# A change to a kernel

A Trainium2 kernel in Tile. Each change is traced through the code before it is run; then its result is given, and at the end why.

## The reference

~~~python
import numpy as np
import jax
import jax.numpy as jnp
def _softmax(x, axis=-1):
    return jax.nn.softmax(x, axis=axis)
def _gelu(x):
    return jax.nn.gelu(x, approximate=True)
def _silu(x):
    return jax.nn.silu(x)
def _sigmoid(x):
    return jax.nn.sigmoid(x)
def _layernorm(x, axis=-1, eps=1e-05):
    m = jnp.mean(x, axis=axis, keepdims=True)
    v = jnp.var(x, axis=axis, keepdims=True)
    return (x - m) / jnp.sqrt(v + eps)
def _scatter_add(tgt, idx, src, axis=0):
    return tgt.at[idx].add(src)
def _segment_sum(src, seg, n):
    return jax.ops.segment_sum(src, seg, n)
kernel_name = 'mk_xattn_seq_d1_seqx_r2_34e14f'
def setup_inputs(seed: int=0):
    np.random.seed(seed)
    _w = jnp.asarray
    def _rec_inputs():
        import jax
        import jax.numpy as jnp
        _rk = jax.random.key(seed)
        x = -0.0003929 + 0.9999 * jax.random.normal(jax.random.fold_in(_rk, 1), (8, 512, 1024), jnp.float32)
        _lenS = 512 - jax.random.randint(jax.random.fold_in(_rk, 7), (8,), 0, max(1, 512 // 4) + 1, jnp.int32)
        _lenS2 = 512 - jax.random.randint(jax.random.fold_in(_rk, 8), (8,), 0, max(1, 512 // 4) + 1, jnp.int32)
        _ctx_2048P = jax.random.normal(jax.random.fold_in(_rk, 11), (8, 16, 1024), jnp.float32)
        _ctx_2048c = jax.random.dirichlet(jax.random.fold_in(_rk, 511), 0.3 * jnp.ones((16,), jnp.float32), (8, 512))
        _ctx_2048t = jnp.einsum('bsk,bkd->bsd', _ctx_2048c, _ctx_2048P)
        _ctx_2048t = _ctx_2048t * jax.lax.rsqrt(jnp.mean(jnp.square(_ctx_2048t)) + 1e-12) * 0.953939
        ctx_2048 = -8.57375e-05 + 0.999917 * (_ctx_2048t + 0.3 * jax.random.normal(jax.random.fold_in(_rk, 611), (8, 512, 1024), jnp.float32))
        _validS = jnp.arange(512)[None, :] < _lenS[:, None]
        _validS2 = jnp.arange(512)[None, :] < _lenS2[:, None]
        _causal = jnp.tril(jnp.ones((512, 512), dtype=bool))
        mask_BxS2_bf1 = jnp.ones((8, 512), dtype=bool)
        return (x, ctx_2048, mask_BxS2_bf1)
    x, ctx_2048, mask_BxS2_bf1 = _rec_inputs()
    def _L0_xattn_setup():
        import jax, jax.numpy as jnp
        import numpy as np
        HIDDEN = 1024
        HEADS = 16
        HEAD_DIM = HIDDEN // HEADS
        LN_EPS = 1e-05
        GATE_INIT = 0.5
        def _layer_norm(x, gamma, beta):
            mu = jnp.mean(x, axis=-1, keepdims=True)
            var = jnp.mean(jnp.square(x - mu), axis=-1, keepdims=True)
            return (x - mu) * jax.lax.rsqrt(var + LN_EPS) * gamma + beta
        key = jax.random.key(seed)
        ks = jax.random.split(key, 8)
        B, T_TEXT, T_AUDIO = (4, 1024, 750)
        s = 0.02
        return {'hidden_states': jax.random.normal(ks[0], (B, T_TEXT, HIDDEN), jnp.float32), 'audio_kv': jax.random.normal(ks[1], (B, T_AUDIO, HIDDEN), jnp.float32), 'audio_attention_mask': jnp.ones((B, T_AUDIO), dtype=bool), 'Wq': jax.random.normal(ks[2], (HIDDEN, HIDDEN), jnp.float32) * s, 'Wk': jax.random.normal(ks[3], (HIDDEN, HIDDEN), jnp.float32) * s, 'Wv': jax.random.normal(ks[4], (HIDDEN, HIDDEN), jnp.float32) * s, 'Wo': jax.random.normal(ks[5], (HIDDEN, HIDDEN), jnp.float32) * s, 'ln_gamma': jnp.ones((HIDDEN,), jnp.float32), 'ln_beta': jnp.zeros((HIDDEN,), jnp.float32), 'gate': jnp.array([GATE_INIT], jnp.float32)}
    _L0_xattn_all = _L0_xattn_setup()
    _L0_xattn_in = {k: v for k, v in _L0_xattn_all.items() if k in ('Wq', 'Wk', 'Wv', 'Wo', 'ln_gamma', 'ln_beta', 'gate')}
    del _L0_xattn_all
    return {'x': x, 'ctx_2048': ctx_2048, 'mask_BxS2_bf1': mask_BxS2_bf1, 'L0_xattn_Wq': _L0_xattn_in['Wq'], 'L0_xattn_Wk': _L0_xattn_in['Wk'], 'L0_xattn_Wv': _L0_xattn_in['Wv'], 'L0_xattn_Wo': _L0_xattn_in['Wo'], 'L0_xattn_ln_gamma': _L0_xattn_in['ln_gamma'], 'L0_xattn_ln_beta': _L0_xattn_in['ln_beta'], 'L0_xattn_gate': _L0_xattn_in['gate']}
def reference(x, ctx_2048, mask_BxS2_bf1, L0_xattn_Wq, L0_xattn_Wk, L0_xattn_Wv, L0_xattn_Wo, L0_xattn_ln_gamma, L0_xattn_ln_beta, L0_xattn_gate):
    import jax
    import jax.numpy as jnp
    def _L0_xattn_ref(hidden_states, audio_kv, audio_attention_mask, Wq, Wk, Wv, Wo, ln_gamma, ln_beta, gate):
        import jax, jax.numpy as jnp
        import numpy as np
        HIDDEN = 1024
        HEADS = 16
        HEAD_DIM = HIDDEN // HEADS
        LN_EPS = 1e-05
        GATE_INIT = 0.5
        def _layer_norm(x, gamma, beta):
            mu = jnp.mean(x, axis=-1, keepdims=True)
            var = jnp.mean(jnp.square(x - mu), axis=-1, keepdims=True)
            return (x - mu) * jax.lax.rsqrt(var + LN_EPS) * gamma + beta
        B, Tt, D = hidden_states.shape
        Ta = audio_kv.shape[1]
        scale = HEAD_DIM ** (-0.5)
        a = _layer_norm(audio_kv, ln_gamma, ln_beta)
        Q = (hidden_states @ Wq.T).reshape(B, Tt, HEADS, HEAD_DIM).transpose(0, 2, 1, 3)
        K = (a @ Wk.T).reshape(B, Ta, HEADS, HEAD_DIM).transpose(0, 2, 1, 3)
        V = (a @ Wv.T).reshape(B, Ta, HEADS, HEAD_DIM).transpose(0, 2, 1, 3)
        scores = jnp.einsum('bhtd,bhsd->bhts', Q, K) * scale
        mask = audio_attention_mask[:, None, None, :]
        scores = jnp.where(mask, scores, jnp.float32(-jnp.inf))
        attn = jax.nn.softmax(scores, axis=-1)
        out = jnp.einsum('bhts,bhsd->bhtd', attn, V)
        out = out.transpose(0, 2, 1, 3).reshape(B, Tt, D)
        out = out @ Wo.T
        return hidden_states + jnp.tanh(gate) * out
    x = _L0_xattn_ref(x, ctx_2048, mask_BxS2_bf1, L0_xattn_Wq, L0_xattn_Wk, L0_xattn_Wv, L0_xattn_Wo, L0_xattn_ln_gamma, L0_xattn_ln_beta, L0_xattn_gate)
    return x
_drawn_inputs = setup_inputs
def setup_inputs(seed=0):
    import zlib
    import numpy as np
    out = dict(_drawn_inputs(seed))
    spreads = {'L0_xattn_ln_gamma': (1.0, 0.6), 'L0_xattn_ln_beta': (0.0, 0.428)}
    factors = {'L0_xattn_Wq': 4.139, 'L0_xattn_Wk': 4.16}
    for name, (base, spread) in spreads.items():
        noise = np.random.default_rng([zlib.crc32(name.encode()), seed]).standard_normal(out[name].shape)
        drawn = base * np.exp(spread * noise) if base else spread * noise
        out[name] = jnp.asarray(drawn.astype(out[name].dtype))
    for name, factor in factors.items():
        out[name] = (out[name] * factor).astype(out[name].dtype)
    return out
~~~

## The kernel

This version passes the check below.

~~~python
from contextlib import ExitStack
import concourse.bass as bass
import concourse.tile as tile
from concourse import mybir
from concourse.masks import make_identity
from concourse._compat import with_exitstack
FP = mybir.dt.float32
FR = mybir.dt.float32r
U8 = mybir.dt.uint8
AF = mybir.ActivationFunctionType
ALU = mybir.AluOpType
PSUM = bass.MemoryType.PSUM
B, T, S, D, H = 8, 512, 512, 1024, 16
NC = D // 128
NP = H // 2
BIG = 3.0e38
ADD, SUB = ALU.add, ALU.subtract
ASIDE = {1: (ADD, ((0, 0), (1, 1))), 2: (ADD, ((1, 0), (1, 1))), 3: (None, ((0, 0),)), 4: (None, ((1, 1),)),
         5: (ADD, ((0, 0), (0, 1))), 6: (SUB, ((1, 0), (0, 0))), 7: (SUB, ((0, 1), (1, 1)))}
BSIDE = {1: (ADD, ((0, 0), (1, 1))), 2: (None, ((0, 0),)), 3: (SUB, ((0, 1), (1, 1))), 4: (SUB, ((1, 0), (0, 0))),
         5: (None, ((1, 1),)), 6: (ADD, ((0, 0), (0, 1))), 7: (ADD, ((1, 0), (1, 1)))}
ORDER = (1, 2, 5, 3, 6, 4, 7)
EARLY, LATE = ORDER[:4], ORDER[4:]
SPLIT = ((0, 0), (0, 1), (1, 0))
@with_exitstack
def tile_cross_attention(
    ctx: ExitStack,
    tc: tile.TileContext,
    x: bass.AP,
    xT: bass.AP,
    c: bass.AP,
    mask: bass.AP,
    wq: bass.AP,
    wk: bass.AP,
    wv: bass.AP,
    wo: bass.AP,
    gamma: bass.AP,
    beta: bass.AP,
    gate: bass.AP,
    out: bass.AP,
):
    nc = tc.nc
    const = ctx.enter_context(tc.tile_pool(name="const", bufs=1))
    wpool = ctx.enter_context(tc.tile_pool(name="w", bufs=8))
    wraw = ctx.enter_context(tc.tile_pool(name="wraw", bufs=3))
    ident = const.tile([128, 128], FP)
    make_identity(nc, ident)
    gam = const.tile([128, NC], FP)
    bet = const.tile([128, NC], FP)
    nc.sync.dma_start(out=gam, in_=gamma)
    nc.sync.dma_start(out=bet, in_=beta)
    tg = const.tile([128, 1], FP)
    nc.sync.dma_start(out=tg, in_=gate.partition_broadcast(128))
    nc.scalar.activation(tg, tg, AF.Tanh)
    neghalf = const.tile([128, 1], FP)
    nc.vector.memset(neghalf, -0.5)
    ad = [tc.dram_tile([128, NC, S], FP, name=f"ad{b}") for b in range(B)]
    kd = [[tc.dram_tile([64, 2, 2, S], FR, name=f"kd{b}_{p}") for p in range(NP)] for b in range(B)]
    vd = [tc.dram_tile([128, NP, 4, 256], FR, name=f"vd{b}") for b in range(B)]
    od = [tc.dram_tile([128, NP, T], FP, name=f"od{b}") for b in range(B)]
    def split(hi, lo, src, scale=None):
        if scale is None:
            nc.scalar.copy(hi, src)
            nc.vector.tensor_tensor(lo, src, hi, SUB)
        else:
            nc.scalar.mul(hi, src, scale)
            nc.vector.scalar_tensor_tensor(lo, src, scale, hi, ALU.mult, SUB)
    def raw_block(src, kb, ob, n):
        raw = wraw.tile([128, 512], FP, name="wr", tag="wr")
        nc.sync.dma_start(out=raw, in_=src[kb * 4 + n, :, bass.ts(ob, 512)])
        return raw
    def load_weight(src, scale):
        w = wpool.tile([128, 2, D], FR, name="w", tag="w")
        for h in range(2):
            raw = wraw.tile([128, 512], FP, name="wr", tag="wr")
            nc.sync.dma_start(out=raw, in_=src[:, bass.ts(h, 512)])
            split(w[:, 0, bass.ts(h, 512)], w[:, 1, bass.ts(h, 512)], raw, scale)
        return w
    def weight_side(pool, block, sign, blocks, half, eng):
        w = pool.tile([128, 2, 2, 512], FR, name="w", tag="w")
        for n in range(2):
            r = [block(kb, ob, half * 2 + n) for kb, ob in blocks]
            if len(r) == 2:
                t = wraw.tile([128, 512], FP, name="ws", tag="ws", bufs=2)
                eng.tensor_tensor(t, r[0], r[1], sign)
                r = [t]
            split(w[:, 0, n, :], w[:, 1, n, :], r[0])
        return w
    def data_side(pool, tmp, raw, m, eng):
        sign, blocks = ASIDE[m]
        r = [raw[:, kb * 4:kb * 4 + 4, bass.ts(sb, 128)] for sb, kb in blocks]
        if len(r) == 2:
            t = tmp.tile([128, 4, 128], FP, name="sa", tag="sa")
            eng.tensor_tensor(t, r[0], r[1], sign)
            r = [t]
        a = pool.tile([128, 2, 4, 128], FR, name="sw", tag="sw")
        split(a[:, 0], a[:, 1], r[0])
        return a
    def take(m, ps, t, new, emit):
        if m in (1, 2, 5):
            t[m] = new(m)
            nc.scalar.copy(t[m], ps)
            if m != 1:
                nc.gpsimd.tensor_tensor(t[1], t[1], t[m], SUB)
            return
        n, row, col = {3: (5, 0, 1), 6: (5, 1, 1), 4: (2, 1, 0), 7: (2, 0, 0)}[m]
        nc.vector.tensor_tensor(t[n], ps, t[n], ADD)
        emit(row, col, t[n])
        if m in (3, 4):
            nc.gpsimd.tensor_tensor(t[n], t[n], t[1], ADD)
    def products(b, ws, pools, raws, emit, weight=None, between=None):
        swp, tmp, tpool, psum, ahead = pools
        items = [(m, q) for m in ORDER for q in range(2)]
        sides, t = {}, [{}, {}]
        def build(k):
            if k < len(items):
                m, q = items[k]
                sides[k] = data_side(swp, tmp, raws[q], m, nc.vector if m == 1 else nc.gpsimd)
            if k == len(items) - 1:
                raws.clear()
        for k in range(ahead):
            build(k)
        for k, (m, q) in enumerate(items):
            if weight and q == 0:
                weight(m)
            ps = psum.tile([128, 512], FP, name="bank", tag="bank")
            a = sides.pop(k)
            for n in range(4):
                w = ws[m][n // 2]
                for e, (l, h) in enumerate(SPLIT):
                    nc.tensor.matmul(ps, a[:, l, n, :], w[:, h, n % 2, :],
                                     start=n == 0 and e == 0, stop=n == 3 and e == 2)
            build(k + ahead)
            if between:
                between(k)
            take(m, ps, t[q], lambda i: tpool.tile([128, 512], FP, name=f"m{i}", tag=f"m{i}"),
                 lambda row, col, src: emit(b, q, row, col, src))
    wvs, wks, wqs, wos = {}, {}, [], {}
    with ExitStack() as es:
        wx = es.enter_context(tc.tile_pool(name="wx", bufs=6))
        def pool_of(m):
            return wpool if m in EARLY else wx
        with ExitStack() as es1:
            cp = es1.enter_context(tc.tile_pool(name="ctx", bufs=2))
            rp = es1.enter_context(tc.tile_pool(name="ar", bufs=2))
            tmp = es1.enter_context(tc.tile_pool(name="sa", bufs=2))
            tpool = es1.enter_context(tc.tile_pool(name="t", bufs=2))
            vst = es1.enter_context(tc.tile_pool(name="vst", bufs=2))
            sm = es1.enter_context(tc.tile_pool(name="smA", bufs=4))
            ptr = es1.enter_context(tc.tile_pool(name="ptr", bufs=2, space=PSUM))
            psum = es1.enter_context(tc.tile_pool(name="pv", bufs=6, space=PSUM))
            raws = {}
            def normalise(b, st):
                q, h = divmod(st, 2)
                ct = cp.tile([128, D], FP, name="ct", tag="ct")
                nc.sync.dma_start(out=ct, in_=c[b, bass.ts(st, 128), :])
                stats = sm.tile([128, 2, 6], FP, name="st")
                nc.vector.bn_stats(stats[:, 0, :], ct[:, 0:512])
                nc.vector.bn_stats(stats[:, 1, :], ct[:, 512:1024])
                mv = sm.tile([128, 2], FP, name="mv")
                nc.vector.bn_aggr(mv, stats)
                rs = sm.tile([128, 2], FP, name="rs")
                nc.vector.tensor_scalar(rs[:, 0:1], mv[:, 0:1], -1.0, None, ALU.mult)
                nc.vector.tensor_scalar(rs[:, 1:2], mv[:, 1:2], 1e-5, None, ALU.add)
                nc.gpsimd.tensor_tensor(rs[:, 1:2], rs[:, 1:2], neghalf, ALU.pow)
                (nc.vector if b == 0 else nc.gpsimd).tensor_scalar(ct, ct, rs[:, 0:1], rs[:, 1:2], ADD, ALU.mult)
                if h == 0:
                    raws.setdefault(b, {})[q] = rp.tile([128, NC, 256], FP, name="ar", tag="ar")
                raw = raws[b][q]
                for g in range(2):
                    tp = ptr.tile([128, 4, 128], FP, name="tp", tag="tp")
                    for j in range(4):
                        nc.tensor.transpose(tp[:, j, :], ct[:, bass.ts(g * 4 + j, 128)], ident)
                    for j in range(4):
                        dc = g * 4 + j
                        dst = raw[:, dc, bass.ts(h, 128)]
                        if j == 0:
                            nc.vector.tensor_scalar(dst, tp[:, j, :], gam[:, dc:dc + 1], bet[:, dc:dc + 1],
                                                    ALU.mult, ADD)
                        else:
                            nc.scalar.activation(dst, tp[:, j, :], AF.Identity,
                                                 bias=bet[:, dc:dc + 1], scale=gam[:, dc:dc + 1])
                if h == 1:
                    nc.sync.dma_start(out=ad[b][:, :, bass.ts(q, 256)], in_=raw)
            def store_v(b, q, row, col, src):
                vs = vst.tile([128, 4, 4, 64], FR, name="vs", tag="vs")
                src = src.rearrange("p (q r e) -> p q r e", r=2, e=64)
                split(vs[:, :, 0:4:3, :], vs[:, :, 1:3, :], src)
                nc.sync.dma_start(out=vd[b][:, bass.ts(col, 4), q * 2 + row, :].bitcast(FP),
                                  in_=vs.rearrange("p q a e -> p q (a e)").bitcast(FP))
            for st in range(4):
                normalise(0, st)
            with ExitStack() as es2:
                swp = es2.enter_context(tc.tile_pool(name="sw0", bufs=3))
                rw = es2.enter_context(tc.tile_pool(name="rw", bufs=4))
                kept = {}
                def kept_block(kb, ob, n):
                    if (kb, ob, n) not in kept:
                        tag = {(0, 0): "r11", (1, 1): "r22"}.get((kb, ob), "r12")
                        r = rw.tile([128, 512], FP, name=tag, tag=tag)
                        nc.sync.dma_start(out=r, in_=wv[kb * 4 + n, :, bass.ts(ob, 512)])
                        kept[kb, ob, n] = r
                    return kept[kb, ob, n]
                def first_weight(m):
                    wvs[m] = [weight_side(pool_of(m), kept_block, *BSIDE[m], h, nc.vector) for h in range(2)]
                products(0, wvs, (swp, tmp, tpool, psum, 2), raws[0], store_v, first_weight)
            with ExitStack() as es2:
                swp = es2.enter_context(tc.tile_pool(name="sw", bufs=9))
                for st in range(4):
                    normalise(1, st)
                def between(b, k):
                    if b + 1 < B and k in (7, 9, 11, 13):
                        normalise(b + 1, (k - 7) // 2)
                    if b == B - 1 and k % 2 == 1:
                        m = ORDER[k // 2]
                        sign, blocks = ASIDE[m]
                        wks[m] = [weight_side(pool_of(m), lambda kb, ob, n: raw_block(wk, kb, ob, n), sign,
                                              [(kb, ob) for ob, kb in blocks], h, nc.gpsimd) for h in range(2)]
                for b in range(1, B):
                    products(b, wvs, (swp, tmp, tpool, psum, 7), raws[b], store_v,
                             between=lambda k: between(b, k))
        with ExitStack() as es1:
            rp = es1.enter_context(tc.tile_pool(name="kr", bufs=4))
            swp = es1.enter_context(tc.tile_pool(name="sk", bufs=6))
            tmp = es1.enter_context(tc.tile_pool(name="sb", bufs=2))
            tpool = es1.enter_context(tc.tile_pool(name="tk", bufs=4))
            kst = es1.enter_context(tc.tile_pool(name="kst", bufs=2))
            psum = es1.enter_context(tc.tile_pool(name="pk", bufs=8, space=PSUM))
            items = [(pb, m, n) for pb in range(B // 2) for m in ORDER for n in range(4)]
            kept, sides, AHEAD = {}, {}, 5
            def kept_block(pb, kb, sb, n):
                key = (pb, kb, sb, n)
                if key not in kept:
                    tag = {(0, 0): "r11", (1, 1): "r22"}.get((kb, sb), "r12")
                    r = rp.tile([128, S], FP, name=tag, tag=tag)
                    nc.sync.dma_start(out=r, in_=ad[2 * pb + sb][:, kb * 4 + n, :])
                    kept[key] = r
                return kept[key]
            def build(k):
                if k >= len(items):
                    return
                pb, m, n = items[k]
                sign, blocks = BSIDE[m]
                r = [kept_block(pb, kb, sb, n) for kb, sb in blocks]
                if len(r) == 2:
                    t = tmp.tile([128, S], FP, name="sb", tag="sb")
                    (nc.vector if m == 1 else nc.gpsimd).tensor_tensor(t, r[0], r[1], sign)
                    r = [t]
                a = swp.tile([128, 2, S], FR, name="sk", tag="sk")
                split(a[:, 0], a[:, 1], r[0])
                sides[k] = a
            def store_k(pb, hp, row, col, src):
                ks = kst.tile([128, 2, S], FR, name="ks", tag="ks")
                split(ks[:, 0, :], ks[:, 1, :], src)
                for j in range(2):
                    nc.sync.dma_start(out=kd[2 * pb + col][row * 4 + hp][:, j, :, :].bitcast(FP),
                                      in_=ks[bass.ts(j, 64), :, :].bitcast(FP))
            for k in range(AHEAD):
                build(k)
            for k, (pb, m, n) in enumerate(items):
                if n == 0:
                    banks = [psum.tile([128, S], FP, name="bank", tag="bank") for _ in range(4)]
                    if m == ORDER[0]:
                        t = [{} for _ in range(4)]
                a, w = sides.pop(k), wks[m][n // 2]
                for hp in range(4):
                    for e, (h, l) in enumerate(SPLIT):
                        nc.tensor.matmul(banks[hp], w[:, h, n % 2, bass.ts(hp, 128)], a[:, l],
                                         start=n == 0 and e == 0, stop=n == 3 and e == 2)
                build(k + AHEAD)
                if n == 3:
                    for hp in range(4):
                        take(m, banks[hp], t[hp], lambda i: tpool.tile([128, S], FP, name=f"k{i}", tag=f"k{i}"),
                             lambda row, col, src: store_k(pb, hp, row, col, src))
                    if pb == B // 2 - 1 and m in EARLY:
                        for i in range(2):
                            wqs.append(load_weight(wq[len(wqs)], -0.125))
    def output_weight(pool, m, half):
        return weight_side(pool, lambda kb, ob, n: raw_block(wo, kb, ob, n), *BSIDE[m], half, nc.gpsimd)
    with ExitStack() as es:
        ring = es.enter_context(tc.tile_pool(name="xT", bufs=12))
        kp = es.enter_context(tc.tile_pool(name="k", bufs=2))
        vp = es.enter_context(tc.tile_pool(name="v", bufs=2))
        mp = es.enter_context(tc.tile_pool(name="mask", bufs=2))
        qp = es.enter_context(tc.tile_pool(name="q", bufs=2))
        sp = es.enter_context(tc.tile_pool(name="s", bufs=2))
        pp = es.enter_context(tc.tile_pool(name="p", bufs=10))
        ptp = es.enter_context(tc.tile_pool(name="pt", bufs=3))
        op = es.enter_context(tc.tile_pool(name="o", bufs=2))
        sm = es.enter_context(tc.tile_pool(name="smB", bufs=8))
        pq = es.enter_context(tc.tile_pool(name="pq", bufs=2, space=PSUM))
        psp = es.enter_context(tc.tile_pool(name="psp", bufs=2, space=PSUM))
        ptt = es.enter_context(tc.tile_pool(name="ptt", bufs=2, space=PSUM))
        ppv = es.enter_context(tc.tile_pool(name="ppv", bufs=2, space=PSUM))
        NPAIR = B * NP
        xts = [[] for _ in range(B)]
        mbs, qs, kts, vts, ots, p4s, pts, pos, qps = {}, {}, {}, {}, {}, {}, {}, {}, {}
        def load_x(b, dc):
            xr = wraw.tile([128, T], FP, name="wr", tag="wr")
            nc.sync.dma_start(out=xr, in_=xT[b, dc])
            t = ring.tile([128, 2, T], FR, name="xt", tag="xt")
            nc.scalar.copy(t[:, 0, :], xr)
            nc.gpsimd.tensor_tensor(t[:, 1, :], xr, t[:, 0, :], ALU.subtract)
            xts[b].append(t)
        def load_mask(b):
            mu = mp.tile([128, S], U8, name="mu", tag="mu")
            nc.sync.dma_start(out=mu, in_=mask[b].partition_broadcast(128))
            mb = mp.tile([128, S], FP, name="mb", tag="mb")
            nc.gpsimd.tensor_scalar(mb, mu, -BIG, BIG, ALU.mult, ALU.add)
            nc.gpsimd.tensor_scalar(mb, mb, 1.0e6, 0.0, ALU.mult, ALU.add)
            mbs[b] = mb
        def load_kv(i):
            b, hp = divmod(i, NP)
            kt = kp.tile([128, 2, 2, S], FR, name="kt", tag="kt")
            for j in range(2):
                nc.gpsimd.dma_start(out=kt[bass.ts(j, 64)], in_=kd[b][hp])
            vt = vp.tile([128, 4, 2, 128], FR, name="vt", tag="vt")
            nc.gpsimd.dma_start(out=vt.rearrange("p c h e -> p c (h e)"), in_=vd[b][:, hp, :, :])
            kts[i], vts[i] = kt, vt
        def q_part(i, dc):
            b, hp = divmod(i, NP)
            w = wqs[hp].rearrange("p l (c o) -> p l c o", o=128)
            if dc == 0:
                qps[i] = pq.tile([128, 512], FP, name="psq", tag="psq")
            for n, (l, m) in enumerate(((0, 0), (0, 1), (1, 0))):
                nc.tensor.matmul(qps[i], w[:, l, dc, :], xts[b][dc][:, m, :],
                                 start=(dc == 0 and n == 0), stop=(dc == NC - 1 and n == 2))
            if dc == NC - 1:
                ps = qps.pop(i)
                q = qp.tile([128, 2, T], FR, name="q", tag="q")
                for j in range(2):
                    a, z = bass.ts(j, 64), bass.ts(1 - j, 64)
                    nc.scalar.copy(q[a, j, :], ps[a])
                    nc.vector.tensor_tensor(q[z, j, :], ps[a], q[a, j, :], ALU.subtract)
                qs[i] = q
                if b == B - 1:
                    m, h = EARLY[hp // 2], hp % 2
                    wos.setdefault(m, []).append(output_weight(wpool, m, h))
        def scores(g, tt):
            i, j = divmod(g, 2)
            ps = psp.tile([128, S], FP, name="pss", tag="pss")
            for l in range(2):
                nc.tensor.matmul(ps, qs[i][:, j, bass.ts(tt, 128)], kts[i][:, j, l, :], start=(l == 0), stop=(l == 1))
            sc = sp.tile([128, S], FP, name="sc", tag="sc")
            mn = sm.tile([128, 1], FP, name="mn", tag="mn")
            nc.vector.tensor_tensor_reduce(sc, ps, mbs[i // NP], 1.0, BIG, ALU.add, ALU.min, mn)
            p = pp.tile([128, S], FP, name="p", tag="p")
            ssum = sm.tile([128, 1], FP, name="ssum", tag="ssum")
            nc.scalar.activation(p, sc, AF.Exp, bias=mn, scale=-1.0, accum_out=ssum)
            rinv = sm.tile([128, 1], FP, name="rinv", tag="rinv")
            nc.vector.reciprocal(rinv, ssum)
            nc.gpsimd.tensor_scalar(p, p, rinv, 0.0, ALU.mult, ALU.add)
            p4s.setdefault(g, []).append(p)
        def transposes(g, st):
            tp = ptt.tile([128, T], FP, name="tp", tag="tp")
            for tt in range(4):
                nc.tensor.transpose(tp[:, bass.ts(tt, 128)], p4s[g][tt][:, bass.ts(st, 128)], ident)
            pt = ptp.tile([128, 2, T], FR, name="pt", tag="pt")
            nc.scalar.copy(pt[:, 0, :], tp)
            nc.vector.tensor_tensor(pt[:, 1, :], tp, pt[:, 0, :], ALU.subtract)
            pts[g, st] = pt
        def values(g, st):
            i, j = divmod(g, 2)
            if st == 0:
                pos[g] = ppv.tile([128, T], FP, name="po", tag="po")
            po, pt = pos[g], pts.pop((g, st))
            for l in range(2):
                nc.tensor.matmul(po, vts[i][:, st, j, :], pt[:, l, :],
                                 start=(st == 0 and l == 0), stop=(st == 3 and l == 1))
            if st == 3:
                if j == 0:
                    ots[i] = op.tile([128, T], FP, name="ot", tag="ot")
                a, z = bass.ts(j, 64), bass.ts(1 - j, 64)
                ol = op.tile([128, T], FP, name="ol", tag="ol")
                nc.scalar.copy(ol[a], po[z])
                nc.vector.tensor_tensor(ots[i][a], po[a], ol[a], ALU.add)
                if j == 1:
                    nc.sync.dma_start(out=od[i // NP][:, i % NP, :], in_=ots[i])
        LT, LV, LQ = 5, 6, 2
        for dc in range(NC):
            load_x(0, dc)
        load_mask(0)
        load_kv(0)
        for dc in range(NC):
            q_part(0, dc)
        load_kv(1)
        for dc in range(LQ):
            q_part(1, dc)
        for k in range(8 * NPAIR + LV):
            i, r = divmod(k, 8)
            b, hp = divmod(i, NP)
            if i < NPAIR:
                if r == 0 and 1 <= i < NPAIR - 1:
                    load_kv(i + 1)
                if b + 1 < B:
                    if r == 4 and hp == 3:
                        load_mask(b + 1)
                    if r == 2 and 2 <= hp <= 5:
                        load_x(b + 1, hp - 2)
                    if hp == 6 and r in (0, 2, 4, 6):
                        load_x(b + 1, 4 + r // 2)
                scores(*divmod(k, 4))
            if 0 <= k - LT < 8 * NPAIR:
                transposes(*divmod(k - LT, 4))
            if 0 <= k - LV:
                values(*divmod(k - LV, 4))
            n, dc = divmod(k + LQ, 8)
            if n + 1 < NPAIR:
                q_part(n + 1, dc)
    with ExitStack() as es:
        wx = es.enter_context(tc.tile_pool(name="wy", bufs=6))
        rp = es.enter_context(tc.tile_pool(name="or", bufs=2))
        swp = es.enter_context(tc.tile_pool(name="so", bufs=9))
        tmp = es.enter_context(tc.tile_pool(name="sc", bufs=2))
        tpool = es.enter_context(tc.tile_pool(name="u", bufs=2))
        xp = es.enter_context(tc.tile_pool(name="xres", bufs=4))
        yp = es.enter_context(tc.tile_pool(name="y", bufs=3))
        psum = es.enter_context(tc.tile_pool(name="py", bufs=8, space=PSUM))
        raws = {}
        def load_o(b, q):
            raws.setdefault(b, {})[q] = rp.tile([128, NC, 256], FP, name="or", tag="or")
            nc.sync.dma_start(out=raws[b][q], in_=od[b][:, :, bass.ts(q, 256)])
        def store_y(b, q, row, col, src):
            at = (b, bass.ts(q * 2 + row, 128), bass.ts(col, 512))
            xr = xp.tile([128, 512], FP, name="xres", tag="xres")
            nc.sync.dma_start(out=xr, in_=x[at])
            y = yp.tile([128, 512], FP, name="y", tag="y")
            nc.vector.scalar_tensor_tensor(y, src, tg, xr, ALU.mult, ADD)
            nc.sync.dma_start(out=out[at], in_=y)
        def late_weight(m):
            if m in LATE:
                wos[m] = [output_weight(wx, m, h) for h in range(2)]
        def between(b, k):
            if b + 1 < B and k in (7, 9):
                load_o(b + 1, (k - 7) // 2)
        for q in range(2):
            load_o(0, q)
        for b in range(B):
            products(b, wos, (swp, tmp, tpool, psum, 7), raws[b], store_y,
                     late_weight if b == 0 else None, lambda k: between(b, k))
def kernel(**inputs):
    import numpy as np
    import concourse.bacc as bacc
    from concourse.bass_utils import run_bass_kernel_spmd
    g = {k: np.asarray(v) for k, v in inputs.items()}
    x = np.ascontiguousarray(g["x"])
    def by_head(w):
        return w.T.reshape(NC, 128, NP, 128).transpose(2, 1, 0, 3).reshape(NP, 128, D)
    def by_chunk(w):
        return w.T.reshape(NC, 128, D)
    ins = {
        "x": x,
        "xT": x.transpose(0, 2, 1).reshape(B, NC, 128, T),
        "ctx": g["ctx_2048"],
        "mask": np.ascontiguousarray(g["mask_BxS2_bf1"]).view(np.uint8),
        "wq": by_head(g["L0_xattn_Wq"]),
        "wk": by_chunk(g["L0_xattn_Wk"]),
        "wv": by_chunk(g["L0_xattn_Wv"]),
        "wo": by_chunk(g["L0_xattn_Wo"]),
        "gamma": g["L0_xattn_ln_gamma"].reshape(NC, 128).T,
        "beta": g["L0_xattn_ln_beta"].reshape(NC, 128).T,
        "gate": g["L0_xattn_gate"],
    }
    nc = bacc.Bacc("TRN2", target_bir_lowering=False, num_devices=1)
    arrays, args = {}, []
    for name, a in ins.items():
        a = np.ascontiguousarray(a)
        arrays[f"in_{name}_dram"] = a
        args.append(nc.dram_tensor(f"in_{name}_dram", a.shape, mybir.dt.from_np(a.dtype), kind="ExternalInput").ap())
    args.append(nc.dram_tensor("out_0_dram", (B, T, D), FP, kind="ExternalOutput").ap())
    with tile.TileContext(nc) as tc:
        tile_cross_attention(tc, *args)
    r = run_bass_kernel_spmd(nc, [arrays], core_ids=[0])
    return r.results[0]["out_0_dram"]
~~~

## The check

Each version is built for the chip and then run in the instruction-level simulator with its race detector on. The run must end, and the outputs must be finite and agree with the reference within bounds. A version can fail by a data race, a semaphore race, a deadlock, NaN or inf, wrong values, a read of memory that it has not written, or a refusal by the build. The simulator fills memory that was never written with NaN and refuses most reads of bytes that still belong to an earlier tile. Tile gives a tile its slot at its first write; tiles of one tag take their slots in the order in which the code first writes them, while other ready work may be reordered; a deadlock over slots is found when the kernel is built.

## Change 1, to the kernel above

~~~diff
--- before.py
+++ after.py
@@ -55,7 +55,7 @@
     neghalf = const.tile([128, 1], FP)
     nc.vector.memset(neghalf, -0.5)
     ad = [tc.dram_tile([128, NC, S], FP, name=f"ad{b}") for b in range(B)]
-    kd = [[tc.dram_tile([64, 2, 2, S], FR, name=f"kd{b}_{p}") for p in range(NP)] for b in range(B)]
+    kd = [[tc.dram_tile([128, 2, S], FR, name=f"kd{b}_{p}") for p in range(NP)] for b in range(B)]
     vd = [tc.dram_tile([128, NP, 4, 256], FR, name=f"vd{b}") for b in range(B)]
     od = [tc.dram_tile([128, NP, T], FP, name=f"od{b}") for b in range(B)]
     def split(hi, lo, src, scale=None):
@@ -76,13 +76,13 @@
             nc.sync.dma_start(out=raw, in_=src[:, bass.ts(h, 512)])
             split(w[:, 0, bass.ts(h, 512)], w[:, 1, bass.ts(h, 512)], raw, scale)
         return w
-    def weight_side(pool, block, sign, blocks, half, eng):
+    def weight_side(pool, block, sign, blocks, half, eng, keep=None):
         w = pool.tile([128, 2, 2, 512], FR, name="w", tag="w")
         for n in range(2):
             r = [block(kb, ob, half * 2 + n) for kb, ob in blocks]
             if len(r) == 2:
-                t = wraw.tile([128, 512], FP, name="ws", tag="ws", bufs=2)
-                eng.tensor_tensor(t, r[0], r[1], sign)
+                t = r[0] if keep is None else wraw.tile([128, 512], FP, name="wr", tag="wr")
+                eng[n].tensor_tensor(t, r[0], r[1], sign)
                 r = [t]
             split(w[:, 0, n, :], w[:, 1, n, :], r[0])
         return w
@@ -141,8 +141,9 @@
         def pool_of(m):
             return wpool if m in EARLY else wx
         with ExitStack() as es1:
-            cp = es1.enter_context(tc.tile_pool(name="ctx", bufs=2))
-            rp = es1.enter_context(tc.tile_pool(name="ar", bufs=2))
+            cp = es1.enter_context(tc.tile_pool(name="ctx", bufs=3))
+            rp = es1.enter_context(tc.tile_pool(name="ar", bufs=3))
+            swp = es1.enter_context(tc.tile_pool(name="sw", bufs=7))
             tmp = es1.enter_context(tc.tile_pool(name="sa", bufs=2))
             tpool = es1.enter_context(tc.tile_pool(name="t", bufs=2))
             vst = es1.enter_context(tc.tile_pool(name="vst", bufs=2))
@@ -163,7 +164,7 @@
                 nc.vector.tensor_scalar(rs[:, 0:1], mv[:, 0:1], -1.0, None, ALU.mult)
                 nc.vector.tensor_scalar(rs[:, 1:2], mv[:, 1:2], 1e-5, None, ALU.add)
                 nc.gpsimd.tensor_tensor(rs[:, 1:2], rs[:, 1:2], neghalf, ALU.pow)
-                (nc.vector if b == 0 else nc.gpsimd).tensor_scalar(ct, ct, rs[:, 0:1], rs[:, 1:2], ADD, ALU.mult)
+                (nc.vector if b == 0 and h == 0 else nc.gpsimd).tensor_scalar(ct, ct, rs[:, 0:1], rs[:, 1:2], ADD, ALU.mult)
                 if h == 0:
                     raws.setdefault(b, {})[q] = rp.tile([128, NC, 256], FP, name="ar", tag="ar")
                 raw = raws[b][q]
@@ -188,46 +189,44 @@
                 split(vs[:, :, 0:4:3, :], vs[:, :, 1:3, :], src)
                 nc.sync.dma_start(out=vd[b][:, bass.ts(col, 4), q * 2 + row, :].bitcast(FP),
                                   in_=vs.rearrange("p q a e -> p q (a e)").bitcast(FP))
+            kept = {}
+            def first_block(kb, ob, n):
+                if (kb, ob) not in ((0, 0), (1, 1), (0, 1)):
+                    return raw_block(wv, kb, ob, n)
+                if (kb, ob) not in kept:
+                    kept[kb, ob] = wx.tile([128, 4, 512], FP, name="w", tag="w")
+                    for i in range(4):
+                        nc.sync.dma_start(out=kept[kb, ob][:, i, :], in_=wv[kb * 4 + i, :, bass.ts(ob, 512)])
+                return kept[kb, ob][:, n, :]
+            def first_weight(m):
+                def block(kb, ob, n):
+                    if m == 7 or (m == 4 and n >= 2):
+                        return raw_block(wv, kb, ob, n)
+                    return first_block(kb, ob, n)
+                wvs[m] = [weight_side(pool_of(m), block, *BSIDE[m], h, (nc.vector, nc.gpsimd), True) for h in range(2)]
+            def between(b, k):
+                if b + 1 < B and k in (1, 3, 9, 11):
+                    normalise(b + 1, {1: 0, 3: 1, 9: 2, 11: 3}[k])
+                if b == B - 1 and k % 2 == 1:
+                    m = ORDER[k // 2]
+                    sign, blocks = ASIDE[m]
+                    wks[m] = [weight_side(pool_of(m), lambda kb, ob, n: raw_block(wk, kb, ob, n), sign,
+                                          [(kb, ob) for ob, kb in blocks], h, (nc.gpsimd, nc.vector))
+                              for h in range(2)]
             for st in range(4):
                 normalise(0, st)
-            with ExitStack() as es2:
-                swp = es2.enter_context(tc.tile_pool(name="sw0", bufs=3))
-                rw = es2.enter_context(tc.tile_pool(name="rw", bufs=4))
-                kept = {}
-                def kept_block(kb, ob, n):
-                    if (kb, ob, n) not in kept:
-                        tag = {(0, 0): "r11", (1, 1): "r22"}.get((kb, ob), "r12")
-                        r = rw.tile([128, 512], FP, name=tag, tag=tag)
-                        nc.sync.dma_start(out=r, in_=wv[kb * 4 + n, :, bass.ts(ob, 512)])
-                        kept[kb, ob, n] = r
-                    return kept[kb, ob, n]
-                def first_weight(m):
-                    wvs[m] = [weight_side(pool_of(m), kept_block, *BSIDE[m], h, nc.vector) for h in range(2)]
-                products(0, wvs, (swp, tmp, tpool, psum, 2), raws[0], store_v, first_weight)
-            with ExitStack() as es2:
-                swp = es2.enter_context(tc.tile_pool(name="sw", bufs=9))
-                for st in range(4):
-                    normalise(1, st)
-                def between(b, k):
-                    if b + 1 < B and k in (7, 9, 11, 13):
-                        normalise(b + 1, (k - 7) // 2)
-                    if b == B - 1 and k % 2 == 1:
-                        m = ORDER[k // 2]
-                        sign, blocks = ASIDE[m]
-                        wks[m] = [weight_side(pool_of(m), lambda kb, ob, n: raw_block(wk, kb, ob, n), sign,
-                                              [(kb, ob) for ob, kb in blocks], h, nc.gpsimd) for h in range(2)]
-                for b in range(1, B):
-                    products(b, wvs, (swp, tmp, tpool, psum, 7), raws[b], store_v,
-                             between=lambda k: between(b, k))
+            for b in range(B):
+                products(b, wvs, (swp, tmp, tpool, psum, 5), raws[b], store_v,
+                         first_weight if b == 0 else None, lambda k: between(b, k))
         with ExitStack() as es1:
             rp = es1.enter_context(tc.tile_pool(name="kr", bufs=4))
-            swp = es1.enter_context(tc.tile_pool(name="sk", bufs=6))
-            tmp = es1.enter_context(tc.tile_pool(name="sb", bufs=2))
+            swp = es1.enter_context(tc.tile_pool(name="sk", bufs=5))
+            tmp = es1.enter_context(tc.tile_pool(name="sb", bufs=1))
             tpool = es1.enter_context(tc.tile_pool(name="tk", bufs=4))
-            kst = es1.enter_context(tc.tile_pool(name="kst", bufs=2))
+            kst = es1.enter_context(tc.tile_pool(name="kst", bufs=4))
             psum = es1.enter_context(tc.tile_pool(name="pk", bufs=8, space=PSUM))
             items = [(pb, m, n) for pb in range(B // 2) for m in ORDER for n in range(4)]
-            kept, sides, AHEAD = {}, {}, 5
+            kept, sides, AHEAD = {}, {}, 4
             def kept_block(pb, kb, sb, n):
                 key = (pb, kb, sb, n)
                 if key not in kept:
@@ -243,7 +242,7 @@
                 sign, blocks = BSIDE[m]
                 r = [kept_block(pb, kb, sb, n) for kb, sb in blocks]
                 if len(r) == 2:
-                    t = tmp.tile([128, S], FP, name="sb", tag="sb")
+                    t = r[1] if m in (6, 4) else r[0] if m == 7 else tmp.tile([128, S], FP, name="sb", tag="sb")
                     (nc.vector if m == 1 else nc.gpsimd).tensor_tensor(t, r[0], r[1], sign)
                     r = [t]
                 a = swp.tile([128, 2, S], FR, name="sk", tag="sk")
@@ -252,9 +251,7 @@
             def store_k(pb, hp, row, col, src):
                 ks = kst.tile([128, 2, S], FR, name="ks", tag="ks")
                 split(ks[:, 0, :], ks[:, 1, :], src)
-                for j in range(2):
-                    nc.sync.dma_start(out=kd[2 * pb + col][row * 4 + hp][:, j, :, :].bitcast(FP),
-                                      in_=ks[bass.ts(j, 64), :, :].bitcast(FP))
+                nc.sync.dma_start(out=kd[2 * pb + col][row * 4 + hp].bitcast(FP), in_=ks.bitcast(FP))
             for k in range(AHEAD):
                 build(k)
             for k, (pb, m, n) in enumerate(items):
@@ -276,7 +273,7 @@
                         for i in range(2):
                             wqs.append(load_weight(wq[len(wqs)], -0.125))
     def output_weight(pool, m, half):
-        return weight_side(pool, lambda kb, ob, n: raw_block(wo, kb, ob, n), *BSIDE[m], half, nc.gpsimd)
+        return weight_side(pool, lambda kb, ob, n: raw_block(wo, kb, ob, n), *BSIDE[m], half, (nc.gpsimd, nc.vector))
     with ExitStack() as es:
         ring = es.enter_context(tc.tile_pool(name="xT", bufs=12))
         kp = es.enter_context(tc.tile_pool(name="k", bufs=2))
@@ -313,7 +310,7 @@
             b, hp = divmod(i, NP)
             kt = kp.tile([128, 2, 2, S], FR, name="kt", tag="kt")
             for j in range(2):
-                nc.gpsimd.dma_start(out=kt[bass.ts(j, 64)], in_=kd[b][hp])
+                nc.gpsimd.dma_start(out=kt[bass.ts(j, 64)], in_=kd[b][hp].rearrange("(j d) l s -> d j l s", d=64))
             vt = vp.tile([128, 4, 2, 128], FR, name="vt", tag="vt")
             nc.gpsimd.dma_start(out=vt.rearrange("p c h e -> p c (h e)"), in_=vd[b][:, hp, :, :])
             kts[i], vts[i] = kt, vt
@@ -409,8 +406,8 @@
                 q_part(n + 1, dc)
     with ExitStack() as es:
         wx = es.enter_context(tc.tile_pool(name="wy", bufs=6))
-        rp = es.enter_context(tc.tile_pool(name="or", bufs=2))
-        swp = es.enter_context(tc.tile_pool(name="so", bufs=9))
+        rp = es.enter_context(tc.tile_pool(name="or", bufs=3))
+        swp = es.enter_context(tc.tile_pool(name="so", bufs=8))
         tmp = es.enter_context(tc.tile_pool(name="sc", bufs=2))
         tpool = es.enter_context(tc.tile_pool(name="u", bufs=2))
         xp = es.enter_context(tc.tile_pool(name="xres", bufs=4))
@@ -431,12 +428,12 @@
             if m in LATE:
                 wos[m] = [output_weight(wx, m, h) for h in range(2)]
         def between(b, k):
-            if b + 1 < B and k in (7, 9):
-                load_o(b + 1, (k - 7) // 2)
+            if b + 1 < B and k in (1, 9):
+                load_o(b + 1, k // 9)
         for q in range(2):
             load_o(0, q)
         for b in range(B):
-            products(b, wos, (swp, tmp, tpool, psum, 7), raws[b], store_y,
+            products(b, wos, (swp, tmp, tpool, psum, 6), raws[b], store_y,
                      late_weight if b == 0 else None, lambda k: between(b, k))
 def kernel(**inputs):
     import numpy as np
~~~

### Trace

1. The hunks in order.
 - `kd` DRAM tiles: [64, 2, 2, S] becomes [128, 2, S].
 - `weight_side`: tag `ws` goes; the sum lands in `r[0]` or in a new `wr` tile; `eng` becomes a pair indexed by `n`.
 - V pools: `ctx` 3, `ar` 3, `sw` 7 for all batches.
 - `normalise`: Vector only for `b == 0 and h == 0`, else GpSimd.
 - V phase: `first_block` keeps three wv blocks in `wx`; one loop over `b`, ahead 5; `normalise(b+1)` at k 1, 3, 9, 11.
 - K phase: `sk` 5, `sb` 1, `kst` 4, AHEAD 4; sums in place for m 6, 4, 7; one store DMA per `ks`.
 - `output_weight`: engine pair. `load_kv`: rearranged source.
 - Last phase: `or` 3, `so` 8, ahead 6, `load_o` at k 1 and 9.

2. kd layout. Before, kd[d, j, l, s] was written from `ks[bass.ts(j, 64)]`. Now row j*64+d holds [l, s]. The load uses `rearrange("(j d) l s -> d j l s", d=64)`, shape [64, 2, 2, S], equal to `kt[bass.ts(j, 64)]`. The element at (d, j, l, s) is ks[j*64+d, l, s], as before. The permuted side is DRAM, so the rule that SBUF partitions come from dim 0 is kept. Source and target are both FR, and the load is issued from `nc.gpsimd`; the store bitcasts both sides to FP. `ks.bitcast(FP)` is called on a whole tile, where the old code bitcast slices and rearranged views; `vs.rearrange` and `wqs[hp].rearrange` show tiles carrying view methods. The method itself is not printed.

3. In-place sum in `weight_side`. With `keep is None`, `r[0]` comes from `raw_block` (wk or wo), a fresh `wr` tile read by nobody else. Two raws are live out of three slots. In `first_weight`, keep is True, so kept tiles are not overwritten. For m=4 with n>=2 and for m=7, the live tiles are raw, raw, `t`: exactly 3. The next trip's first raw takes a slot freed by the tensor_tensor just issued, and its `t` takes the slot freed by the earlier split. No later instruction is needed to free a slot, so no cycle. Every `eng` argument is now a tuple: `first_weight`, the wks call and `output_weight` all pass pairs.

4. `wx` slots. Tiles are 4*512*4 = 8192 B, and 2*2*512*4 = 8192 B: same size. First writes in order: #1 (0,0), #2 (1,1) at m=1; #3 (0,1) at m=3; #4, #5 for wvs[6]; #6 for wvs[4] half 0; #7 for half 1; #8, #9 for wvs[7]. Six slots. Does #7 wait for a reader of (0,0) issued after it? The argument n is `half * 2 + n`; half 0 reads (0,0) at n 0 and 1, while half 1 has n 2 and 3 and falls to `if m == 7 or (m == 4 and n >= 2)`, which takes raw blocks. So (0,0) ends before #7. (1,1) was last read at m=3, since m=7 is all raw. (0,1) was last read at m=6, so all three kept blocks are done before #8 and #9.

5. wks at b=7. At k=9 wks[6] becomes #10, #11, following wvs[6] whose last matmuls are k=8 and 9, issued before `between`. At k=11 and 13 the same holds for m=4 and 7. Taken in ring order, #10 falls on the slot of #4, #11 on #5, #12 on #6, #13 on #7, so they match. In `wpool`, wks[1] at k=1 follows wvs[1]'s matmuls k=0 and 1.

6. `kept` and `between` are rebound later in the same function. `kept, sides, AHEAD = {}, {}, 4` runs after the V loop, and `first_block` is called only at b=0. The lambda calling `between(b, k)` runs inside its own loop trip, so the right `b` is seen.

7. `ar` ring of 3. b's q0, q1 hold two; `normalise(b+1, 0)` at k=1 takes the third. At k=9 q1 of b+1 wants b's q0. Its last reader is item 12, built at k=7; item 13 is built at k=8, and `build(k + ahead)` precedes `between`. For b+2's q0 the free slot is b's q1, read last by item 13. `raws.clear()` empties only raws[b]; raws[b+1] is another dict. All four tiles of b+1 are issued by k=11, before `products(b+1)`.

8. `sw`: before build at trip k, items k..k+4 are live; k+5 makes 6 of 7 slots. Item 13 takes item 6's slot, whose matmuls came at trip 6 while 13 is built at trip 8. Three `ct` tiles have no later dependency.

9. V-phase space in bytes: wpool 65536, wraw 6144, wx 49152, ctx 12288, ar 24576, sw 28672, sa 4096, t 12288, vst 8192, total 210944, plus about 1152 for small tiles = 212096. The limit is about 208 KiB, about 212,800. The old peak: wraw 10240, ctx 8192, ar 16384, sw 36864, others equal, again 210944. The peak is unchanged and that one was built. PSUM stays 2+6 banks.

10. K phase in place. Order 1, 2, 5, 3, 6, 4, 7. m=6 writes (0,1), whose other reader is m=3, earlier. m=4 computes (1,0)-(0,0) into (0,0); m=7 does not use (0,0), and m=6 came before. m=7 writes (1,0), read at m=4 before. Tag r12: (0,1) gets four slots at m=3, (1,0) takes them at m=4 once m=6's splits are done. The next pb gets new keys and fresh loads from `ad`. `sb` with one buffer serves m=1 and 3; each is freed by its own split. `sk`: items k..k+3 plus k+4 = 5 slots, k+4 reusing k-1. Space: 24+20+2+24+16+64+6+48 = 204 KiB.

11. Correction to step 3's scope: in-place operation also runs on GpSimd with output equal to one input. It is same-partition, same-index elementwise, as in the existing `t[1], t[1], t[m]`. No PSUM operand reaches GpSimd; `ct` scaling is SBUF only.

12. Last phase. `or` 3: `load_o(b+1, 0)` at k=1 takes the third slot; `k // 9` gives 0 and 1. At k=9, b's q0 was last read by item 12, built at k=6. `so` 8 needs 7. Space 64+6+48+24+32+4+12+8+6 = 204 KiB. The attention phase only loses `ws`.

13. Weighing. No fault was found. The riskiest accesses are the three kept blocks sharing `wx` with late weights, closed by their last reads ((1,1) at m=3, (0,1) at m=6, (0,0) at m=4 half 0), and the overwritten K blocks, closed by ORDER. The residue is whole-tile `bitcast` and the tight but unchanged peak. The forecast is a pass.

Verdict before the run: it passes the check (chance of passing: 90 in 100).

### Result

The version passed the check.

## Why change 1 passed

A near version gave wrong values:

~~~text
output 0 (8, 512, 1024): relative error 1.345e-01 (under 2e-2 is asked for); farthest at (2, 393, 893): 0.4538835883140564 for 1.5215272903442383
~~~

From that version to this one:

~~~diff
--- before.py
+++ after.py
@@ -243,5 +243,5 @@
                 r = [kept_block(pb, kb, sb, n) for kb, sb in blocks]
                 if len(r) == 2:
-                    t = r[0] if m in (6, 4, 7) else tmp.tile([128, S], FP, name="sb", tag="sb")
+                    t = r[1] if m in (6, 4) else r[0] if m == 7 else tmp.tile([128, S], FP, name="sb", tag="sb")
                     (nc.vector if m == 1 else nc.gpsimd).tensor_tensor(t, r[0], r[1], sign)
                     r = [t]
~~~

The place most easily broken is the K phase, where sums now overwrite loaded blocks that `kept` hands out again. `ORDER` runs 1, 2, 5, 3, 6, 4, 7. From `BSIDE`, m=6 is (0,0)+(0,1), m=4 is (1,0)-(0,0), m=7 is (1,0)+(1,1). The line `t = r[1] if m in (6, 4) else r[0] if m == 7 else ...` overwrites (0,1) at m=6, (0,0) at m=4 and (1,0) at m=7. Each is dead by then: (0,1) was last needed at m=3 and m=6 itself, (0,0) at m=4, (1,0) at m=7.

The near version used `r[0]` for all three. There m=6 put (0,0)+(0,1) into (0,0), so m=4 formed (1,0)-(0,0)-(0,1). It stored that into (1,0), which m=7 then read. Two of the seven products had wrong operands, and K with them. Every access was ordered and every byte written, so nothing but values could fail: the message gives relative error 1.345e-01 against 2e-2. The two versions differ in that line alone, so the cause is pinned. The rule comes from the code: a cached block may be overwritten only at its last use.

The trace in hindsight. Step 10 decided it: it names the block each in-place sum overwrites and its other readers, with "m=7 does not use (0,0), and m=6 came before". Recounted: V-phase tiles 210944 bytes plus 1152 padded small ones make 212096, under about 212,800; the K and last phases are 204 KiB of pools each; `sw` uses 6 of 7, `sk` 5 of 5, `so` 7 of 8. Step 13's "closed by ORDER" is half of the reason; the other half is the choice of `r[1]`, which step 10 had worked through. The pass settles step 13's doubt about whole-tile `bitcast` and the tight space for the build. Overwriting in place on the chip is not run.

To carry over. When a sum is moved in place onto a block that a cache such as `kept` returns again, list every later product in `ORDER` that reads that block, and check that the operand chosen as output is at its last use.
